# A change to a kernel

A Trainium2 kernel in Tile. Each change is traced through the code before it is run; then its result is given, and at the end why.

## The inputs

From the reference program:

~~~python
kernel_name = 'mk_conv_preact_d2_conv_nhwc128_61e03d'
~~~

The reference program's inputs, by name, type and shape:

~~~text
x: float32 [32, 56, 56, 128]
L0_conv_rpb_table: float32 [169, 4]
L0_conv_w_qkv: float32 [384, 128]
L0_conv_w_proj: float32 [128, 128]
L0_conv_b_proj: float32 [128]
L1_conv_w0: float32 [128, 128, 32]
L1_conv_w1: float32 [128, 128, 32]
L1_conv_W1: float32 [128, 512]
L1_conv_b1: float32 [512]
L1_conv_W2: float32 [512, 128]
L1_conv_b2: float32 [128]
~~~

## The kernel

This version passes the check below. Parts that the changes do not touch are left out, as marked.

~~~python
from contextlib import ExitStack
from itertools import count
import numpy as np
import concourse.bass as bass
import concourse.tile as tile
from concourse import mybir
from concourse._compat import with_exitstack
from concourse.masks import make_identity
F32 = mybir.dt.float32
AF = mybir.ActivationFunctionType
ALU = mybir.AluOpType
AX = mybir.AxisListType
P = 128
S = 56
C = 128
WS = 7
SS = 3
NH = 4
HD = C // NH
WT = WS * WS
NWR = S // WS
RT = WS * S
NT = S * S
NM = 32
FF = 512
NF = FF // P
TC = 2 * S
NCH = NT // TC
NG = NT // (8 * S)
GT = 8 * S
NL = 4 * S
JP = 64
HB = 512
HALVES = (slice(0, P // 2), slice(P // 2, P))
LINE = (slice(0, S), slice(JP, JP + S))
SQRT_S = float(np.sqrt(float(S)))
QS = HD ** (-0.5)
FF_GROUPS = (HB, HB, HB, HB, HB, 320, 256)
FF_AT = (8, 9, 10, 12, 13, 14, 15)
KB = 32
CONV_BEGIN = NWR + 3
TURNED_BY_PE = 2 * NWR
@with_exitstack
def swin_fourier_kernel(
    ctx: ExitStack,
    tc: tile.TileContext,
    x: bass.AP,
# ... lines 48 to 57 left out
    shift_mask: bass.AP,
    group_avg: bass.AP,
    dct: bass.AP,
    idct_w: bass.AP,
    idct_h: bass.AP,
    out: bass.AP,
):
    nc = tc.nc
    NB = x.shape[0]
    const = ctx.enter_context(tc.tile_pool(name="const", bufs=1))
    big = ctx.enter_context(tc.tile_pool(name="big", bufs=1))
    work = ctx.enter_context(tc.tile_pool(name="work", bufs=2))
    small = ctx.enter_context(tc.tile_pool(name="small", bufs=2))
    psum = ctx.enter_context(tc.tile_pool(name="psum", bufs=2, space=bass.MemoryType.PSUM))
    dram = ctx.enter_context(tc.tile_pool(name="dram", bufs=2, space=bass.MemoryType.DRAM))
    def bank(tag, bufs):
        return psum.tile([P, HB], F32, tag=tag, name=tag, bufs=bufs)
    turns = count()
    attn_banks = [bank(f"pa{i}", 1) for i in range(4)]
    for t in attn_banks:
        nc.vector.memset(t, 0.0)
    def attn_bank():
        return attn_banks[next(turns) % 4]
    conv_turns = count()
    conv_banks = [bank(f"pc{i}", 1) for i in range(4)]
    def conv_bank():
        return conv_banks[next(conv_turns) % 4]
    def chunks_of(t, b, n0, n1):
        tok = t[b].rearrange("h w c -> (h w) c")
        wrap = (S - SS) // 2
        def rows(a, e, t0):
            part = tok[t0 : t0 + (e - a) * TC].rearrange("(n r p) c -> r p n c", r=2, p=S)
            for r, ps in enumerate(LINE):
                yield a, e, ps, part[r]
        if n0 < wrap:
            e = min(n1, wrap)
            yield from rows(n0, e, SS * S + n0 * TC)
        if n0 <= wrap < n1:
            yield wrap, wrap + 1, LINE[0], t[b, S - 1].unsqueeze(1)
            yield wrap, wrap + 1, LINE[1], t[b, 0].unsqueeze(1)
        if n1 > wrap + 1:
            a = max(n0, wrap + 1)
            yield from rows(a, n1, (2 * a + SS) % S * S)
    def halved(dst, lhsT, rhs, start=True, stop=True):
        for p in range(0, dst.shape[0], P // 2):
            ps = slice(p, min(p + P // 2, dst.shape[0]))
            nc.tensor.matmul(dst[ps], lhsT=lhsT[:, ps], rhs=rhs, start=start, stop=stop)
    def load_tokens(im, i):
        n0, n1 = WS * i // 2, WS * (i + 1) // 2
        t = xr_sb[i % 2]
        for a, e, p, src in chunks_of(x, im.b, n0, n1):
            nc.sync.dma_start(t[p, a - n0 : e - n0], src)
        im.xr[i] = t
    def add_bias(im, i):
        n = WS * (i + 1) // 2 - WS * i // 2
        piece = im.xr[i][:, :n]
        nc.gpsimd.tensor_tensor(
            piece, piece, bproj.unsqueeze(1).to_broadcast([P, n, C]), ALU.add
        )
    HW = S // 2
    y_of = [big.tile([P, NM * S + JP - S], F32, tag=f"y{k}", name=f"y{k}") for k in range(2)]
    def load_quarter(b, k, u):
        if b > 1:
            t = work.tile([P, HW, KB], F32, tag="xin", name="xin", bufs=1)
        else:
            t = y_of[k][:, : S * KB].rearrange("p (w c) -> p w c", w=S)
            t = t[:, u * HW : (u + 1) * HW]
        rows = slice(k * (S - KB), k * (S - KB) + KB)
        for cb in range(C // KB):
            cs = slice(cb * KB, (cb + 1) * KB)
            queue = nc.scalar if b == 0 and cb % 2 else nc.sync
            queue.dma_start(t[cs], x[b, rows, u * HW : (u + 1) * HW, cs])
        return t
    xins = {}
    for k in range(2):
        for u in range(2):
            xins[0, k, u] = load_quarter(0, k, u)
    x1 = big.tile([P, NCH, C], F32, tag="x1", name="x1")
    xr_sb = [big.tile([P, 4, C], F32, tag=f"xr{i}", name=f"xr{i}") for i in range(2)]
    oT_sb = [big.tile([P, 2 * RT + JP - S], F32, tag=f"oT{i}", name=f"oT{i}") for i in range(2)]
    for t in xr_sb:
        nc.gpsimd.memset(t, 0.0)
    for t in oT_sb:
        nc.gpsimd.memset(t[:, 2 * RT :], 0.0)
    for t in y_of:
        nc.gpsimd.memset(t[:, NM * S :], 0.0)
    valid = const.tile([P, 1], F32, tag="valid", name="valid")
    nc.gpsimd.memset(valid, 0.0)
    for ps in LINE:
        nc.gpsimd.memset(valid[ps], 1.0)
    FIRST = ("wqkv", "bproj")
    def const_load(shape, src, name):
        t = const.tile(shape, F32, tag=name, name=name)
        (nc.scalar if name in FIRST else nc.sync).dma_start(t, src)
        return t
    wqkv = const_load([P, 3 * C], w_qkv_t, "wqkv")
    wproj = const_load([P, C], w_proj_t, "wproj")
    bproj = const_load([P, C], b_proj.partition_broadcast(P), "bproj")
    rpb = work.tile([P, 4, C], F32, tag="zT", name="rpb").rearrange("p n c -> p (n c)")
    rpb = rpb[:, : NH * WT].rearrange("p (h y x) -> p h y x", h=NH, y=WS)
    nc.vector.memset(rpb, 0.0)
    span = 2 * WS - 1
    with nc.allow_non_contiguous_dma(reason="relative position bias, once"):
        cols = work.tile([P, 4, C], F32, tag="zT", name="rpb_cols").rearrange("p n c -> p (n c)")
        cols = cols[:WS, : NH * span * WS].rearrange("p (h y x) -> p h y x", h=NH, y=span)
        for ix in range(WS):
            src = bass.AP(
                rpb_rev.tensor, rpb_rev.offset + WS - 1 - ix, [[span, NH * span], [1, WS]]
            )
            nc.gpsimd.dma_start(
                cols[ix : ix + 1].rearrange("p h y x -> p (h y) x"), src.unsqueeze(0)
            )
        for iy in range(WS):
            nc.gpsimd.dma_start(
                rpb[iy * WS : (iy + 1) * WS], cols[:, :, WS - 1 - iy : span - iy]
            )
    nc.gpsimd.dma_start(rpb[JP : JP + WT], rpb[0:WT])
    mask_sb = work.tile([P, 4, C], F32, tag="res", name="mask").rearrange("p n c -> p (n c)")
    mask_sb = mask_sb[:, : 4 * WT].rearrange("p (r k j) -> p r k j", r=2, k=2)
    nc.vector.memset(mask_sb, 0.0)
    for hh in range(2):
        rows = slice(hh * JP, hh * JP + WT)
        for k, src in enumerate((shift_mask[:, 0, 0:WT], shift_mask[:, 2, JP : JP + WT])):
            nc.gpsimd.dma_start(mask_sb[rows, :, k], src.rearrange("r p j -> p r j"))
    NP = NWR // 2
    bm = const.tile([P, 2, 2, NP, 2, WT], F32, tag="bm", name="bm")
    nc.gpsimd.memset(bm, 0.0)
    rpb_f = rpb.rearrange("p (t u) y x -> p t u (y x)", u=2)
    def bias_and_mask(engine, r, t, half):
        rows = slice(half * JP, half * JP + WT)
        for k, p0, p1 in ((0, 0, NP - half), (1, NP - half, NP)):
            for p in range(p0, p1):
                engine.tensor_tensor(
                    bm[rows, r, t, p],
                    rpb_f[rows, t],
                    mask_sb[rows, r, k].unsqueeze(1).to_broadcast([WT, 2, WT]),
                    ALU.add,
                )
    with nc.allow_non_contiguous_dma(reason="constant, once"):
        every = group_avg.rearrange("p (g c) -> p g c", c=4)[:, :, 0]
        gavg = const_load([P, C // 4], every, "gavg")
    dct_w = const.tile([P, NM, 2], F32, tag="dct_w", name="dct_w")
    dct_h = const.tile([P, NM, 2], F32, tag="dct_h", name="dct_h")
    dct_k = dct.rearrange("p (k q) -> p k q", q=2)
    for ps in LINE:
        r = ps.start
        nc.sync.dma_start(dct_w[ps], dct_k[:S])
        nc.sync.dma_start(dct_h[r : r + S - SS], dct_k[SS:S])
        nc.sync.dma_start(dct_h[r + S - SS : r + S], dct_k[:SS])
    idctw = const.tile([P, 2 * S], F32, tag="idctw", name="idctw")
    idcth = const.tile([P, S, 2], F32, tag="idcth", name="idcth")
    nc.gpsimd.memset(idctw, 0.0)
    nc.gpsimd.memset(idcth, 0.0)
    def back_weights(li):
        with nc.allow_non_contiguous_dma(reason="constant, once"):
            for blk in range(4 * li, 4 * li + 4):
                ls = slice(blk * NM // 2, (blk + 1) * NM // 2)
                modes = slice(blk // 2 * NM + blk % 2, (blk // 2 + 1) * NM, 2)
                nc.sync.dma_start(idctw[ls], idct_w[modes, li * 2 * S : (li + 1) * 2 * S])
                src = idct_h.rearrange("p (h r) -> p h r", r=4)[modes, :, 2 * li : 2 * li + 2]
                nc.sync.dma_start(idcth[ls, : S - SS], src[:, SS:])
                nc.sync.dma_start(idcth[ls, S - SS :], src[:, :SS])
    w1sb = const.tile([P, NM, C], F32, tag="w1sb", name="w1sb")
    w0sb = const.tile([P, NM, C], F32, tag="w0sb", name="w0sb")
    def mix_weights(k):
        dst, src = ((w1sb, w1), (w0sb, w0))[k // 4]
        m = slice(k % 4 * NM // 4, (k % 4 + 1) * NM // 4)
        nc.sync.dma_start(dst[:, m], src[:, m])
    wff1 = const.tile([P, FF], F32, tag="wff1", name="wff1")
    b1sb = const.tile([P, NF], F32, tag="b1sb", name="b1sb")
    wff2 = const.tile([P, NF, C], F32, tag="wff2", name="wff2")
    b2sb = const.tile([P, C], F32, tag="b2sb", name="b2sb")
    b2half = const.tile([P, JP], F32, tag="b2half", name="b2half")
    def ff_weights():
        nc.sync.dma_start(wff1, W1)
        nc.sync.dma_start(b1sb, b1.rearrange("(f p) -> p f", p=P))
        nc.sync.dma_start(wff2, W2.rearrange("(f p) o -> p f o", p=P))
        nc.sync.dma_start(b2sb, b2.partition_broadcast(P))
        for hs in HALVES:
            nc.sync.dma_start(b2half[hs], b2[hs].partition_broadcast(JP))
    mhalf = const.tile([P, 1], F32, tag="mhalf", name="mhalf")
    nc.gpsimd.memset(mhalf, -0.5)
    gmean = const.tile([P, JP], F32, tag="gmean", name="gmean")
    nc.gpsimd.memset(gmean, 0.0)
    for ps in LINE:
        nc.gpsimd.memset(gmean[ps], 1.0 / (4 * NT))
    ident = work.tile([P, HB], F32, tag="hid", name="ident", bufs=NF)[:, :P]
    make_identity(nc, ident)
    k_sb = big.tile([P, 2, NWR, WT], F32, tag="k", name="k")
    heads = const.tile([P, 2], F32, tag="heads", name="heads")
    nc.vector.memset(heads, 0.0)
    for h in range(NH):
        nc.vector.memset(heads[h * HD : (h + 1) * HD, h % 2 : h % 2 + 1], 1.0)
    q_sb = big.tile([P, RT + JP - WT], F32, tag="q", name="q")
    nc.gpsimd.memset(q_sb, 0.0)
    v_sb = [big.tile([P, NP, C], F32, tag=f"v{i}", name=f"v{i}") for i in range(3)]
    AT = NH * NP * WT
    a_ends = [big.tile([P, AT + JP - WT], F32, tag=f"a{i}", name=f"a{i}") for i in range(2)]
    a_sb = [t[:, :AT].rearrange("p (t w j) -> p t w j", t=NH, w=NP) for t in a_ends]
    for t in a_ends:
        nc.gpsimd.memset(t[:, AT:], 0.0)
    def attn_buffer(r):
        return a_sb[r % 3 if r < TURNED_BY_PE + 2 else r % 2]
    blocks = [
        big.tile([P, 2, NH * NP, KB], F32, tag=f"blocks{i}", name=f"blocks{i}") for i in range(2)
    ]
    for t in blocks:
        nc.gpsimd.memset(t, 0.0)
    class Image:
        pass
    def image_begin(b):
        im = Image()
        im.b = b
        im.half, im.xw, im.xr, im.eT = {}, {}, {}, {}
        return im
    ROWS = (KB, KB + SS)
    def turn_quarter(im, k, u):
        slot = WS * ROWS[k]
        if u == 0:
            im.half[k] = big.tile(
                [P, NWR * WS * ROWS[1] + JP - WT], F32, tag="xw", name="xw", bufs=3
            )
            nc.vector.memset(im.half[k][:, NWR * slot : NWR * slot + JP - WT], 0.0)
        slots = im.half[k][:, : NWR * slot].rearrange("p (j h s) -> p s j h", j=NWR, s=WS)
        slots = slots[:, :, :, :KB]
        xin = xins.pop((im.b, k, u)).rearrange("p (m s) c -> p s m c", s=WS)
        m0, m1 = u * NP, (u + 1) * NP
        nc.vector.transpose(slots[:, : WS - SS, m0:m1], xin[:, SS:])
        if u == 0:
            nc.vector.transpose(slots[:, WS - SS :, NWR - 1], xin[:, :SS, 0])
            nc.vector.transpose(slots[:, WS - SS :, : NP - 1], xin[:, :SS, 1:])
        else:
            nc.vector.transpose(slots[:, WS - SS :, m0 - 1 : m1 - 1], xin[:, :SS])
        im.first = (SS * WS, WS * WS)
        windows = im.half[k][:, : NWR * slot].rearrange("p (j t) -> p j t", j=NWR)
        for i in range(NP):
            t0 = im.first[k] + i * WT
            im.xw[NP * k + i] = windows[:, :, t0 : t0 + WT]
    def copy_wrap(im, copy):
        a, b = (
            t[:, : NWR * WS * n].rearrange("p (j h s) -> p j h s", j=NWR, s=WS)
            for t, n in zip((im.half[0], im.half[1]), ROWS)
        )
        copy(b[:, :, KB:], a[:, :, :SS])
    def row_stats(im, i):
        if i == 0:
            im.st = small.tile([P, NWR, 6], F32, tag="st0", name="st0", bufs=2)
        nc.vector.bn_stats(im.st[:, i], im.xw[i])
    stat = const.tile([P, C // 4], F32, tag="stat", name="stat")
    nc.vector.memset(stat, 0.0)
    def image_norm(im):
        GR = C // 16
        def average(out, src):
            sums = small.tile([P, GR], F32, tag="gsums", name="gsums", bufs=2)
            nc.vector.tensor_reduce(
                sums, src.rearrange("p (g c) -> p g c", c=4), axis=AX.X, op=ALU.add
            )
            nc.vector.tensor_scalar(
                out.rearrange("p (g c) -> p g c", c=4),
                sums.unsqueeze(2).to_broadcast([P, GR, 4]),
                0.25,
                None,
                ALU.mult,
            )
        nc.vector.bn_aggr(stat[:, 0:2], im.st)
        turned = small.tile([P, 32], F32, tag="turned", name="turned", bufs=1)
        nc.vector.transpose(turned, stat)
        mean = small.tile([P, 2, 32], F32, tag="gmeans", name="gmeans", bufs=1)
# ... lines 326 to 330 left out
        back = small.tile([P, 2, 32], F32, tag="back", name="back", bufs=2)
# ... lines 332 to 335 left out
        im.mean = small.tile([P, 1], F32, tag="mean0", name="mean0")
        nc.vector.tensor_scalar(im.mean, gm, -1.0, None, ALU.mult)
        ve = small.tile([P, 1], F32, tag="ve", name="ve")
# ... lines 339 to 341 left out
        rstd = small.tile([P, 1], F32, tag="rstd0", name="rstd0")
        nc.gpsimd.tensor_tensor(rstd, ve, mhalf, ALU.pow)
        im.w = work.tile([P, 3 * C], F32, tag="wn", name="wn")
        im.bias = small.tile([P, 5], F32, tag="bqkv", name="bqkv")
        yield
        nb = small.tile([P, 1], F32, tag="nb0", name="nb0")
# ... lines 348 to 351 left out
        yield
        pb = attn_bank()
        halved(pb[:, 0:1], wqkv[:, 2 * C :], nb)
        nc.vector.tensor_copy(im.bias[:, 2:3], pb[:, 0:1])
        yield
    def product_of(im, i, part):
        p = attn_bank()
        w = im.w[:, part * C : (part + 1) * C]
        halved(p[:, :RT].rearrange("p (j t) -> p j t", t=WT), w, im.xw[i])
        if i == 0:
            halved(p[:, RT : RT + 1], w, im.mean)
        return p
    def attn_q(im, i):
        pq = product_of(im, i, 0)
        if i == 0:
            nc.scalar.mul(im.bias[:, 0:1], pq[:, RT : RT + 1], QS)
        nc.scalar.activation(
            q_sb[:, :RT], pq[:, :RT], AF.Identity, bias=im.bias[:, 0:1], scale=QS
        )
    def attn_k(im, i):
        pk = product_of(im, i, 1)
        if i == 0:
            for u in range(2):
                nc.scalar.mul(
                    im.bias[:, 3 + u : 4 + u], pk[:, RT : RT + 1], heads[:, u : u + 1]
                )
        for u in range(2):
            nc.scalar.activation(
                k_sb[:, u],
                pk[:, :RT].rearrange("p (w j) -> p w j", j=WT),
                AF.Identity,
                bias=im.bias[:, 3 + u : 4 + u],
                scale=heads[:, u : u + 1],
            )
    def attn_v(im, i, r):
        pv = attn_bank()
        for w in range(NWR):
            t0 = w * WS * ROWS[i // NP] + im.first[i // NP] + i % NP * WT
            nc.tensor.matmul(
                pv[HALVES[w % 2], w // 2 * C : (w // 2 + 1) * C],
                lhsT=im.half[i // NP][:, t0 : t0 + JP],
                rhs=im.w[:, 2 * C : 3 * C],
                start=True,
                stop=True,
            )
        nc.scalar.copy(v_sb[r % 3].rearrange("j p c -> j (p c)"), pv)
    def attn_scores(im, i, r):
        q, a = q_sb, attn_buffer(r)
        ps = [attn_bank(), attn_bank()]
        for pr in range(NP):
            for hp in range(2):
# ... lines 403 to 419 left out
    def attn_max(r):
        a3 = attn_buffer(r).rearrange("p t w j -> p (t w) j")
        mx = small.tile([P, 2 * NWR], F32, tag="mx", name="mx")
        nc.vector.tensor_reduce(mx, a3, axis=AX.X, op=ALU.max)
        nc.gpsimd.tensor_tensor(
            a3, a3, mx.unsqueeze(2).to_broadcast([P, 2 * NWR, WT]), ALU.subtract
        )
    def attn_exp(r):
        a2 = attn_buffer(r).rearrange("p t w j -> p (t w j)")
        nc.scalar.activation(a2, a2, AF.Exp)
    def attn_recip(r):
        a3 = attn_buffer(r).rearrange("p t w j -> p (t w) j")
        sm = small.tile([P, 2 * NWR], F32, tag="sm", name="sm")
        nc.vector.tensor_reduce(sm, a3, axis=AX.X, op=ALU.add)
        rs = small.tile([P, 2 * NWR], F32, tag="rs", name="rs")
        nc.vector.reciprocal(rs, sm)
        return rs
# ... lines 437 to 448 left out
        for to, src, k, kb in halves:
# ... lines 450 to 456 left out
    def attn_transpose(im, i, r):
        eT = work.tile([P, NH * NP, JP], F32, tag="eT", name="eT")
# ... lines 459 to 477 left out
        im.eT[i] = eT
    def attn_values(im, i, r, both=False):
# ... lines 480 to 483 left out
        HALF = RT // 2
# ... lines 485 to 520 left out
    def attn_project(im, i):
        if i == 0:
            im.scr = dram.tile([S, S, C], F32, tag="scr", name="scr", bufs=2)
        oT = im.oT
        n0, n1 = WS * i // 2, WS * (i + 1) // 2
        base = i // 2 * WS
# ... lines 527 to 545 left out
        for r, ps in enumerate(LINE):
            nc.sync.dma_start(dst[r], piece[ps])
    def attn_sums(im, i):
        n0, n1 = WS * i // 2, WS * (i + 1) // 2
        piece = x1[:, n0:n1]
        if i == 0:
            im.part = small.tile([P, 4, 2, C // 4], F32, tag="part", name="part", bufs=1)
            im.tot = small.tile([P, 2, C // 4], F32, tag="tot", name="tot")
        nc.vector.tensor_reduce(
            im.part[:, i % 4, 0],
            piece.rearrange("p n (g c) -> p g n c", c=4),
            axis=AX.XY,
            op=ALU.add,
        )
    def attn_squares(im, i):
        n0, n1 = WS * i // 2, WS * (i + 1) // 2
        piece = x1[:, n0:n1]
        im.sq = im.xr.pop(i)[:, : n1 - n0]
        if NWR * im.b + i < CONV_BEGIN:
            im.sq = work.tile([P, HB], F32, tag="hid", name="sq", bufs=NF)
            im.sq = im.sq.rearrange("p (n c) -> p n c", c=C)[:, : n1 - n0]
            nc.gpsimd.tensor_tensor(im.sq, piece, piece, ALU.mult)
        else:
            nc.scalar.activation(im.sq, piece, AF.Square, scale=valid)
    def sum_squares(im, i):
        nc.vector.tensor_reduce(
            im.part[:, i % 4, 1],
            im.sq.rearrange("p n (g c) -> p g n c", c=4),
            axis=AX.XY,
            op=ALU.add,
        )
    def add_sums(im, i):
        if i:
            nc.gpsimd.tensor_tensor(
                im.tot, im.part[:, 0] if i == 1 else im.tot, im.part[:, i % 4], ALU.add
            )
    def fourier_stats(im):
# ... lines 583 to 589 left out
        own = small.tile([P, 2, C // 4], F32, tag="own", name="own", bufs=1)
# ... lines 591 to 598 left out
        ms = small.tile([P, 2], F32, tag="ms", name="ms")
        nc.vector.tensor_reduce(ms, own, axis=AX.X, op=ALU.add)
        yield
        nvar = small.tile([P, 1], F32, tag="nm2", name="nm2")
# ... lines 603 to 610 left out
        ve = small.tile([P, 1], F32, tag="ve1", name="ve1")
        nc.gpsimd.tensor_scalar(ve, nvar, -1.0, 1e-5, ALU.mult, ALU.add)
        rstd = small.tile([P, 1], F32, tag="rstd1", name="rstd1")
        nc.gpsimd.tensor_tensor(rstd, ve, mhalf, ALU.pow)
        im.rstd = rstd
        yield
        shift = small.tile([P, 1], F32, tag="shift", name="shift")
# ... lines 618 to 620 left out
        im.shift = shift
        yield
    CH = 7
# ... lines 624 to 629 left out
        py = [conv_bank(), conv_bank()]
# ... lines 631 to 644 left out
        im.py[width, h] = py
    def turn_modes(im, width, h, r):
        p = im.py[width, h][r]
        t = work.tile([P, 4, C], F32, tag="z", name="modes", bufs=4)
        t = t.rearrange("p k c -> p (k c)")[:, : 2 * CH * KB]
        nc.vector.transpose(t, p[:, : 2 * CH * KB])
        im.modes.setdefault((width, h), []).append(t)
    def scale_modes(im, width, h, r):
        y = y_of[width][:, : NM * S].rearrange("p (k h n r) -> p h r n k", k=NM, h=2, r=2)[:, h]
        t = im.modes[width, h][r]
        nc.scalar.mul(y[:, r], t.rearrange("p (n k) -> p n k", k=NM), im.rstd)
    def shift_modes(im, width):
        y = y_of[width][:, :S]
        nc.scalar.activation(y, y, AF.Identity, bias=im.shift)
    def load_columns(im, h):
        t = work.tile([P, 2 * CH, C], F32, tag="htok", name="htok", bufs=1)
        src = im.scr.rearrange("h (n r) c -> r h n c", r=2)
        for r, ps in enumerate(LINE):
            nc.sync.dma_start(t[ps], src[r, :, 2 * CH * h : 2 * CH * (h + 1)])
        im.cols[h] = t
    def mix(im, width, g):
        wmix = w0sb if width else w1sb
        y = y_of[width]
        if g == 0:
            im.zscr[width] = dram.tile([S, 2, NM // 2, C], F32, tag="zscr", name="zscr", bufs=3)
# ... lines 670 to 680 left out
        z = work.tile([P, 4, C], F32, tag="z", name="z", bufs=4)
# ... lines 682 to 686 left out
    LINES = [(l, min(16, S - l)) for l in range(0, S, 16)]
    def load_modes(im, width, g):
        l0, n = LINES[g]
        zT = work.tile([P, 4, C], F32, tag="zT", name="zT", bufs=2)
        nc.sync.dma_start(
            zT[:, : n // 4],
            im.zscr[width][l0 : l0 + n].rearrange("(m r) u k c -> (r u k) m c", r=4),
        )
        im.zT[width, g] = zT
    def modes_back(im, width, g):
        if not width and g == 0:
            im.xf = big.tile([P, S, S], F32, tag="xf", name="xf", bufs=2)
# ... lines 699 to 713 left out
        im.px[width, g] = px
# ... lines 715 to 728 left out
    def ff_in(im, g):
        t0, n = sum(FF_GROUPS[:g]), FF_GROUPS[g]
# ... lines 731 to 733 left out
        res = work.tile([P, 4, C], F32, tag="res", name="res")
# ... lines 735 to 740 left out
        im.res = res
        im.hid = []
        for f in range(NF):
            ph = conv_bank()
            halved(ph[:, :n], wff1[:, f * P : (f + 1) * P], xff[:, t0 : t0 + n])
            hf = work.tile([P, HB], F32, tag="hid", name="hid", bufs=NF)
            nc.scalar.activation(hf[:, :n], ph[:, :n], AF.Relu, bias=b1sb[:, f : f + 1])
            im.hid.append(hf)
    def ff_bias(im, g):
        k, last = FF_GROUPS[g] // P, FF_GROUPS[g] % P
        nc.gpsimd.tensor_tensor(
            im.res[:, :k],
            im.res[:, :k],
            b2sb.unsqueeze(1).to_broadcast([P, k, C]),
            ALU.add,
        )
        if last:
            part = im.res[:, k, :JP]
            nc.gpsimd.tensor_tensor(part, part, b2half, ALU.add)
    def ff_out(im, g):
        t0, n = sum(FF_GROUPS[:g]), FF_GROUPS[g]
# ... lines 762 to 816 left out
    images = {}
    def row(r):
        return (images[r // NWR], r % NWR) if 0 <= r < NB * NWR else (None, 0)
    def fourier(cycle):
        b, c = divmod(cycle - CONV_BEGIN, NWR)
        return [(images[b - k], c + k * NWR) for k in (1, 0) if 0 <= b - k < NB]
    def back_groups(c):
        if c in (5, 6, 7):
            return [(c == 7, (c + 1) % 2 * 2 + j) for j in range(2)]
        return [(True, c // 2 - 3)] if c in (10, 12) else []
    def load_back(cycle):
        for im, c in fourier(cycle):
            for width, g in back_groups(c):
                load_modes(im, width, g)
    def start_stats(im):
        im.stats = fourier_stats(im)
        im.cols, im.zT, im.zscr = {}, {}, {}
        im.py, im.modes, im.px = {}, {}, {}
        next(im.stats)
    def load_first(cycle):
        for im, c in fourier(cycle):
            if c == 0:
                load_columns(im, 0)
    def divide(cycle):
        if row(cycle - 1)[0]:
            attn_divide(cycle - 1, attn_recip(cycle - 1))
    def turn(cycle):
        im, i = row(cycle - 2)
        if im:
            attn_transpose(im, i, cycle - 2)
    def next_tokens(cycle):
        im, i = row(cycle - 2)
        if im:
            load_tokens(im, i)
    def tokens_bias(cycle):
        im, i = row(cycle - 3)
        if im:
            add_bias(im, i)
    def halves_first(cycle):
        begins = [im for im, c in fourier(cycle) if c == 0]
        last, j = row(cycle - 4)
        if cycle % NWR == NWR - 1:
            norm_step(cycle)
        tokens_bias(cycle)
        im, i = row(cycle)
        behind_short = im and i == NWR - 1
        if behind_short:
            attn_q(im, i)
            attn_exp(cycle - 1)
        if cycle == CONV_BEGIN or (cycle - 1) % NWR not in EARLY:
            divide(cycle)
        if last and cycle > CONV_BEGIN:
            attn_sums(last, j)
        next_quarter(cycle)
        if im:
            if not behind_short:
                attn_q(im, i)
            attn_k(im, i)
            if i == NWR - 2:
                wrap_rows(cycle)
        late = im and i in LATE_SQUARES
        if last and cycle > CONV_BEGIN and not late:
            attn_squares(last, j)
            sum_squares(last, j)
        if not late:
            next_tokens(cycle)
        if cycle % NWR == 0:
            norm_step(cycle)
        for im, c in fourier(cycle):
            if c in FF_AT:
                ff_in(im, FF_AT.index(c))
        for im in begins:
            start_stats(im)
    def behind_max(cycle):
        if cycle % NWR == NWR - 1:
            norm_step(cycle)
        turn(cycle)
        for im, c in fourier(cycle):
            if c == 0:
                next(im.stats, None)
            if c in FF_AT:
                ff_bias(im, FF_AT.index(c))
        last, j = row(cycle - 4)
        if last and j < NWR - 1:
            add_sums(last, j)
        next_groups(cycle)
    def has_ff(cycle):
        return any(c in FF_AT for _, c in fourier(cycle))
    def half_columns(cycle, rest=False):
        for im, c in fourier(cycle):
            if rest and c != 3:
                continue
            if c == 3:
                for g in range(2):
                    mix(im, False, g + 2 * rest)
            elif c in (4, 5):
                for g in (2 * c - 8, 2 * c - 7):
                    mix(im, True, g)
    def quarters(cycle):
        def back():
            for im, c in fourier(cycle):
                for width, g in back_groups(c):
                    modes_back(im, width, g)
                    if c < 8:
                        fetch_back(im, width, g)
        if not has_ff(cycle):
            back()
        im, i = row(cycle)
        if im:
            attn_scores(im, i, cycle)
        if has_ff(cycle):
            back()
    def eighths(cycle):
        im, i = row(cycle - 3)
        if im:
            attn_values(im, i, cycle - 3, cycle % NWR in VALUES_BY_ACT)
            if row(cycle)[0] and cycle % NWR in LATE_SQUARES:
                attn_squares(*row(cycle - 4))
        for im, c in fourier(cycle):
            if c == 0:
                for h in range(2):
                    transform(im, True, h)
                    for r in range(2):
                        turn_modes(im, True, h, r)
                next(im.stats)
            if c == 1:
                for r in range(2):
                    scale_modes(im, True, 1, r)
                shift_modes(im, True)
            if c in (1, 2):
                transform(im, False, c - 1)
                if c == 1:
                    load_columns(im, 1)
    def last_fetch(cycle):
        for im, c in fourier(cycle):
            if c > 8:
                for width, g in back_groups(c):
                    fetch_back(im, width, g)
    def columns_turn(cycle, r):
        for im, c in fourier(cycle):
            if c in (1, 2):
                turn_modes(im, False, c - 1, r)
    def scale_first(cycle, r):
        for im, c in fourier(cycle):
            if c == 0 and r == 0:
                for k in range(2):
                    scale_modes(im, True, 0, k)
            elif c in (1, 2):
                scale_modes(im, False, c - 1, r)
                if (c, r) == (2, 1):
                    shift_modes(im, False)
    def norm_step(cycle):
        b = (cycle + 1) // NWR
        if b < NB:
            im = images[b]
            if not hasattr(im, "norm"):
                im.norm = image_norm(im)
            next(im.norm)
# ... lines 975 to 990 left out
    def next_quarter(cycle):
        b, quarter, late, _ = next_steps(cycle)
        if quarter:
            turn_quarter(images[b], *quarter)
        if late and (b, *late) not in xins:
            xins[(b, *late)] = load_quarter(b, *late)
    def wrap_rows(cycle):
        b = next_steps(cycle)[0]
        if b < NB:
            copy_wrap(images[b], nc.scalar.copy)
    def next_groups(cycle):
        b, _, late, rows = next_steps(cycle)
        if late:
            turn_quarter(images[b], *late)
        for j in rows:
            row_stats(images[b], j)
    def last_out(cycle):
        for im, c in fourier(cycle):
            if c in FF_AT:
                ff_out(im, FF_AT.index(c))
    EARLY = (0, 3, 4, 5, 7)
    VALUES_BY_ACT = (3, 6, 7)
    LATE_SQUARES = (6, 7)
    def halves_last(cycle):
        im, i = row(cycle)
        if im:
            attn_v(im, i, cycle)
        scale_first(cycle, 0)
        if has_ff(cycle):
            half_columns(cycle)
        half_columns(cycle, True)
        load_back(cycle + 1)
        next_begin(cycle)
        if cycle % NWR == NWR - 1:
            norm_step(cycle)
        if row(cycle)[0] and cycle % NWR != NWR - 2:
            attn_exp(cycle)
        scale_first(cycle, 1)
        if row(cycle)[0] and cycle % NWR in EARLY:
            divide(cycle + 1)
        im, j = row(cycle - 3)
        if im:
            last_out(cycle)
            attn_project(im, j)
    def next_begin(cycle):
        b, quarter, _, _ = next_steps(cycle + 1)
        if quarter:
            if quarter == (0, 0):
                images[b] = image_begin(b)
            if (b, *quarter) not in xins:
                xins[(b, *quarter)] = load_quarter(b, *quarter)
    def first_rows(cycle):
        im, i = row(cycle)
        im3, i3 = row(cycle - 3)
        if cycle > 3:
            next_tokens(cycle)
        if im:
            attn_q(im, i)
            attn_k(im, i)
        if cycle == NWR:
            norm_step(cycle)
        last, j = row(cycle - 4)
        if last:
            attn_sums(last, j)
        if cycle >= NWR:
            next_quarter(cycle)
        if cycle:
            attn_exp(cycle - 1)
        if im3:
            attn_values(im3, i3, cycle - 3, True)
        tokens_bias(cycle)
        if im:
            attn_scores(im, i, cycle)
            attn_max(cycle)
        if last:
            attn_squares(last, j)
            sum_squares(last, j)
            add_sums(last, j)
        divide(cycle)
        turn(cycle)
        if im3:
            attn_project(im3, i3)
        if cycle in (0, NWR - 1):
            norm_step(cycle)
        if im:
            attn_v(im, i, cycle)
        if cycle == 0:
            for half in range(2):
                bias_and_mask(nc.vector, 1, 1, half)
        next_begin(cycle)
        if cycle < NWR:
            next_quarter(cycle)
        if cycle == NWR - 2:
            wrap_rows(cycle)
        next_groups(cycle)
        if cycle == NWR - 2:
            for _ in range(2):
                norm_step(NWR - 1)
        if cycle in (3, 5):
            back_weights(cycle // 2 - 1)
        if cycle == 6:
            ff_weights()
        if cycle == CONV_BEGIN - 1:
            attn_sums(im3, i3)
            attn_squares(im3, i3)
            sum_squares(im3, i3)
            attn_exp(cycle)
    ET = mybir.EngineType
    with tc.manual_schedule(engines={ET.PE, ET.Activation, ET.DVE, ET.Pool}):
        with tc.manual_schedule(engines={ET.SP}):
            images[0] = image_begin(0)
            for k in range(2):
                for u in range(2):
                    turn_quarter(images[0], k, u)
                if k:
                    copy_wrap(images[0], nc.vector.tensor_copy)
                for u in range(2):
                    xins[1, k, u] = load_quarter(1, k, u)
                for i in range(NP * k, NP * k + NP):
                    row_stats(images[0], i)
            for i in range(2):
                load_tokens(images[0], i)
            for m in range(8):
                mix_weights(m)
            for _ in range(3):
                norm_step(-1)
            for r, t in ((0, 0), (0, 1), (1, 0)):
                for half in range(2):
                    bias_and_mask(nc.vector, r, t, half)
            extra = big.tile([P, S, S], F32, tag="xf", name="a_extra", bufs=2)
            extra = extra.rearrange("p r w -> p (r w)")[:, : AT + JP - WT]
            nc.gpsimd.memset(extra[:, AT:], 0.0)
            a_ends.append(extra)
            a_sb.append(extra[:, :AT].rearrange("p (t w j) -> p t w j", t=NH, w=NP))
            for cycle in range(CONV_BEGIN):
                first_rows(cycle)
        for cycle in range(CONV_BEGIN, NB * NWR + CONV_BEGIN + FF_AT[-1] - NWR + 1):
            halves_first(cycle)
            if not row(cycle - 3)[0]:
                eighths(cycle)
                for r in range(2):
                    columns_turn(cycle, r)
                behind_max(cycle)
                half_columns(cycle)
                half_columns(cycle, True)
                scale_first(cycle, 0)
                scale_first(cycle, 1)
                load_first(cycle)
                last_out(cycle)
                quarters(cycle)
                last_fetch(cycle)
                load_back(cycle + 1)
                continue
            if not has_ff(cycle):
                half_columns(cycle)
            eighths(cycle)
            early = any(c == 10 for _, c in fourier(cycle))
            if early:
                columns_turn(cycle, 0)
            quarters(cycle)
            if row(cycle)[0]:
                attn_max(cycle)
            if not early:
                columns_turn(cycle, 0)
            columns_turn(cycle, 1)
            last_fetch(cycle)
            if row(cycle)[0] and cycle % NWR in LATE_SQUARES:
                sum_squares(*row(cycle - 4))
                next_tokens(cycle)
            behind_max(cycle)
            load_first(cycle)
            halves_last(cycle)
def _constants():
    inner, edge = np.zeros(WS, np.int64), (np.arange(WS) >= WS - SS).astype(np.int64)
    mask = np.zeros((2, 3, P, WT), np.float32)
    for r, rows in enumerate((inner, edge)):
        for s in range(3):
            for half in range(2):
                cols = edge if (s == 2 and half == 1) else inner
                region = (2 * rows[:, None] + cols[None, :]).reshape(-1)
                m = np.where(region[:, None] != region[None, :], -100.0, 0.0)
                mask[r, s, half * JP : half * JP + WT] = m
    gavg = np.kron(np.eye(C // 4), np.full((4, 4), 0.25)).astype(np.float32)
    n = np.arange(S)
    d = np.cos(np.pi * (n[None, :] + 0.5) * np.arange(NM)[:, None] / S) * np.sqrt(2.0 / S)
    d[0] = np.sqrt(1.0 / S)
    two, four = np.eye(2), np.eye(4)
    dct = np.einsum("rq,kw->rwkq", two, d).reshape(TC, 2 * NM)
    idct_w = np.einsum("rq,kw->rkqw", four, d).reshape(4 * NM, NL)
    idct_h = np.einsum("rq,kh->rkhq", four, d).reshape(4 * NM, NL)
    out = {"shift_mask": mask, "group_avg": gavg, "dct": dct}
    out |= {"idct_w": idct_w, "idct_h": idct_h}
    return {k: np.ascontiguousarray(v, dtype=np.float32) for k, v in out.items()}
def kernel(**inputs):
    import concourse.bacc as _bacc
# ... lines 1186 to 1203 left out
    for name, a in given.items():
        a = np.ascontiguousarray(a)
        arrays[f"in_{name}_dram"] = a
        args.append(
            nc.dram_tensor(
                f"in_{name}_dram", a.shape, mybir.dt.from_np(a.dtype), kind="ExternalInput"
            ).ap()
        )
    args.append(nc.dram_tensor("out_0_dram", x.shape, F32, kind="ExternalOutput").ap())
    with tile.TileContext(nc) as tc:
        swin_fourier_kernel(tc, *args)
    r = _run(nc, [arrays], core_ids=[0])
    return r.results[0]["out_0_dram"]
~~~

## The check

Each version is built for the chip and then run in the instruction-level simulator with its race detector on. The run must end, and the outputs must be finite and agree with the reference within bounds. A version can fail by a data race, a semaphore race, a deadlock, NaN or inf, wrong values, a read of memory that it has not written, or a refusal by the build. The simulator fills memory that was never written with NaN and refuses most reads of bytes that still belong to an earlier tile. Tile gives a tile its slot at its first write; tiles of one tag take their slots in the order in which the code first writes them, while other ready work may be reordered; a deadlock over slots is found when the kernel is built.

## Change 1, to the kernel above

~~~diff
--- before.py
+++ after.py
@@ -72,6 +72,10 @@
     dram = ctx.enter_context(tc.tile_pool(name="dram", bufs=2, space=bass.MemoryType.DRAM))
     def bank(tag, bufs):
         return psum.tile([P, HB], F32, tag=tag, name=tag, bufs=bufs)
+    ET = mybir.EngineType
+    ctx.enter_context(tc.manual_schedule(engines={ET.PE, ET.Activation, ET.DVE, ET.Pool}))
+    in_order = ctx.enter_context(ExitStack())
+    in_order.enter_context(tc.manual_schedule(engines={ET.SP}))
     turns = count()
     attn_banks = [bank(f"pa{i}", 1) for i in range(4)]
     for t in attn_banks:
@@ -125,13 +129,37 @@
         rows = slice(k * (S - KB), k * (S - KB) + KB)
         for cb in range(C // KB):
             cs = slice(cb * KB, (cb + 1) * KB)
-            queue = nc.scalar if b == 0 and cb % 2 else nc.sync
-            queue.dma_start(t[cs], x[b, rows, u * HW : (u + 1) * HW, cs])
+            nc.sync.dma_start(t[cs], x[b, rows, u * HW : (u + 1) * HW, cs])
         return t
+    turned_in = work.tile([P, 4, C], F32, tag="z", name="turned_in", bufs=4)
+    turned_in = turned_in.rearrange("p n c -> p (n c)")[:, :S]
+    nc.gpsimd.memset(turned_in, 0.0)
+    for part, base in (
+        (turned_in[:, : S - SS], -SS),
+        (turned_in[:, : S - SS], -SS - JP),
+        (turned_in[:, S - SS :], 0),
+        (turned_in[:, S - SS :], -JP),
+    ):
+        nc.gpsimd.affine_select(
+            out=part,
+            in_=part,
+            compare_op=ALU.not_equal,
+            fill=1.0,
+            base=base,
+            pattern=[[-1, part.shape[1]]],
+            channel_multiplier=1,
+        )
+    NQ = NCH // 4
+    def lines_of(p):
+        t = y_of[p // 2][:, : 2 * NQ * C].rearrange("p (n c) -> p n c", c=C)
+        return t[:, p % 2 * NQ : (p % 2 + 1) * NQ]
+    def load_lines(p):
+        for a, e, ps, src in chunks_of(x, 0, NQ * p, NQ * (p + 1)):
+            queue = nc.sync if ps == LINE[0] else nc.scalar
+            queue.dma_start(lines_of(p)[ps, a - NQ * p : e - NQ * p], src)
     xins = {}
-    for k in range(2):
-        for u in range(2):
-            xins[0, k, u] = load_quarter(0, k, u)
+    for p in range(4):
+        load_lines(p)
     x1 = big.tile([P, NCH, C], F32, tag="x1", name="x1")
     xr_sb = [big.tile([P, 4, C], F32, tag=f"xr{i}", name=f"xr{i}") for i in range(2)]
     oT_sb = [big.tile([P, 2 * RT + JP - S], F32, tag=f"oT{i}", name=f"oT{i}") for i in range(2)]
@@ -167,11 +195,13 @@
             nc.gpsimd.dma_start(
                 cols[ix : ix + 1].rearrange("p h y x -> p (h y) x"), src.unsqueeze(0)
             )
-        for iy in range(WS):
-            nc.gpsimd.dma_start(
-                rpb[iy * WS : (iy + 1) * WS], cols[:, :, WS - 1 - iy : span - iy]
-            )
-    nc.gpsimd.dma_start(rpb[JP : JP + WT], rpb[0:WT])
+    def place_rpb():
+        with nc.allow_non_contiguous_dma(reason="relative position bias, once"):
+            for iy in range(WS):
+                nc.sync.dma_start(
+                    rpb[iy * WS : (iy + 1) * WS], cols[:, :, WS - 1 - iy : span - iy]
+                )
+            nc.sync.dma_start(rpb[JP : JP + WT], rpb[0:WT])
     mask_sb = work.tile([P, 4, C], F32, tag="res", name="mask").rearrange("p n c -> p (n c)")
     mask_sb = mask_sb[:, : 4 * WT].rearrange("p (r k j) -> p r k j", r=2, k=2)
     nc.vector.memset(mask_sb, 0.0)
@@ -193,17 +223,19 @@
                     mask_sb[rows, r, k].unsqueeze(1).to_broadcast([WT, 2, WT]),
                     ALU.add,
                 )
-    with nc.allow_non_contiguous_dma(reason="constant, once"):
-        every = group_avg.rearrange("p (g c) -> p g c", c=4)[:, :, 0]
-        gavg = const_load([P, C // 4], every, "gavg")
+    gavg = const.tile([P, C // 4], F32, tag="gavg", name="gavg")
     dct_w = const.tile([P, NM, 2], F32, tag="dct_w", name="dct_w")
     dct_h = const.tile([P, NM, 2], F32, tag="dct_h", name="dct_h")
-    dct_k = dct.rearrange("p (k q) -> p k q", q=2)
-    for ps in LINE:
-        r = ps.start
-        nc.sync.dma_start(dct_w[ps], dct_k[:S])
-        nc.sync.dma_start(dct_h[r : r + S - SS], dct_k[SS:S])
-        nc.sync.dma_start(dct_h[r + S - SS : r + S], dct_k[:SS])
+    def dct_weights():
+        dct_k = dct.rearrange("p (k q) -> p k q", q=2)
+        for ps in LINE:
+            r = ps.start
+            nc.sync.dma_start(dct_w[ps], dct_k[:S])
+            nc.sync.dma_start(dct_h[r : r + S - SS], dct_k[SS:S])
+            nc.sync.dma_start(dct_h[r + S - SS : r + S], dct_k[:SS])
+        with nc.allow_non_contiguous_dma(reason="constant, once"):
+            every = group_avg.rearrange("p (g c) -> p g c", c=4)[:, :, 0]
+            nc.sync.dma_start(gavg, every)
     idctw = const.tile([P, 2 * S], F32, tag="idctw", name="idctw")
     idcth = const.tile([P, S, 2], F32, tag="idcth", name="idcth")
     nc.gpsimd.memset(idctw, 0.0)
@@ -261,8 +293,9 @@
     blocks = [
         big.tile([P, 2, NH * NP, KB], F32, tag=f"blocks{i}", name=f"blocks{i}") for i in range(2)
     ]
-    for t in blocks:
-        nc.gpsimd.memset(t, 0.0)
+    def clear_blocks():
+        for t in blocks:
+            nc.gpsimd.memset(t, 0.0)
     class Image:
         pass
     def image_begin(b):
@@ -271,13 +304,43 @@
         im.half, im.xw, im.xr, im.eT = {}, {}, {}, {}
         return im
     ROWS = (KB, KB + SS)
+    def half_begin(im, k):
+        slot = WS * ROWS[k]
+        im.half[k] = big.tile(
+            [P, NWR * WS * ROWS[1] + JP - WT], F32, tag="xw", name="xw", bufs=3
+        )
+        nc.vector.memset(im.half[k][:, NWR * slot : NWR * slot + JP - WT], 0.0)
+    def half_windows(im, k):
+        im.first = (SS * WS, WS * WS)
+        windows = im.half[k][:, : NWR * WS * ROWS[k]].rearrange("p (j t) -> p j t", j=NWR)
+        for i in range(NP):
+            t0 = im.first[k] + i * WT
+            im.xw[NP * k + i] = windows[:, :, t0 : t0 + WT]
+    def turn_lines(im, p):
+        k = p // 2
+        slots = im.half[k][:, : NWR * WS * ROWS[k]]
+        slots = slots.rearrange("p (j h s) -> p h j s", j=NWR, s=WS)
+        banks = [(conv_bank, attn_bank)[k]() for _ in range(2)]
+        for n in range(NQ):
+            for r, ps in enumerate(LINE):
+                nc.tensor.matmul(
+                    banks[r][:, n * S : (n + 1) * S],
+                    lhsT=lines_of(p)[ps, n],
+                    rhs=turned_in[ps],
+                    start=True,
+                    stop=True,
+                )
+        for r, t in enumerate(banks):
+            h = 2 * NQ * p + r + (SS if k == 0 else WS - S // 2)
+            nc.scalar.copy(
+                slots[:, h : h + 2 * NQ - 1 : 2],
+                t[:, :RT].rearrange("p (n j s) -> p n j s", n=NQ, s=WS),
+            )
+            nc.vector.bn_stats(im.st[:, 2 * p + r], t[:, :RT])
     def turn_quarter(im, k, u):
         slot = WS * ROWS[k]
         if u == 0:
-            im.half[k] = big.tile(
-                [P, NWR * WS * ROWS[1] + JP - WT], F32, tag="xw", name="xw", bufs=3
-            )
-            nc.vector.memset(im.half[k][:, NWR * slot : NWR * slot + JP - WT], 0.0)
+            half_begin(im, k)
         slots = im.half[k][:, : NWR * slot].rearrange("p (j h s) -> p s j h", j=NWR, s=WS)
         slots = slots[:, :, :, :KB]
         xin = xins.pop((im.b, k, u)).rearrange("p (m s) c -> p s m c", s=WS)
@@ -288,11 +351,7 @@
             nc.vector.transpose(slots[:, WS - SS :, : NP - 1], xin[:, :SS, 1:])
         else:
             nc.vector.transpose(slots[:, WS - SS :, m0 - 1 : m1 - 1], xin[:, :SS])
-        im.first = (SS * WS, WS * WS)
-        windows = im.half[k][:, : NWR * slot].rearrange("p (j t) -> p j t", j=NWR)
-        for i in range(NP):
-            t0 = im.first[k] + i * WT
-            im.xw[NP * k + i] = windows[:, :, t0 : t0 + WT]
+        half_windows(im, k)
     def copy_wrap(im, copy):
         a, b = (
             t[:, : NWR * WS * n].rearrange("p (j h s) -> p j h s", j=NWR, s=WS)
@@ -1095,71 +1154,77 @@
             attn_squares(im3, i3)
             sum_squares(im3, i3)
             attn_exp(cycle)
-    ET = mybir.EngineType
-    with tc.manual_schedule(engines={ET.PE, ET.Activation, ET.DVE, ET.Pool}):
-        with tc.manual_schedule(engines={ET.SP}):
-            images[0] = image_begin(0)
-            for k in range(2):
-                for u in range(2):
-                    turn_quarter(images[0], k, u)
-                if k:
-                    copy_wrap(images[0], nc.vector.tensor_copy)
-                for u in range(2):
-                    xins[1, k, u] = load_quarter(1, k, u)
-                for i in range(NP * k, NP * k + NP):
-                    row_stats(images[0], i)
-            for i in range(2):
-                load_tokens(images[0], i)
-            for m in range(8):
-                mix_weights(m)
-            for _ in range(3):
-                norm_step(-1)
-            for r, t in ((0, 0), (0, 1), (1, 0)):
-                for half in range(2):
-                    bias_and_mask(nc.vector, r, t, half)
-            extra = big.tile([P, S, S], F32, tag="xf", name="a_extra", bufs=2)
-            extra = extra.rearrange("p r w -> p (r w)")[:, : AT + JP - WT]
-            nc.gpsimd.memset(extra[:, AT:], 0.0)
-            a_ends.append(extra)
-            a_sb.append(extra[:, :AT].rearrange("p (t w j) -> p t w j", t=NH, w=NP))
-            for cycle in range(CONV_BEGIN):
-                first_rows(cycle)
-        for cycle in range(CONV_BEGIN, NB * NWR + CONV_BEGIN + FF_AT[-1] - NWR + 1):
-            halves_first(cycle)
-            if not row(cycle - 3)[0]:
-                eighths(cycle)
-                for r in range(2):
-                    columns_turn(cycle, r)
-                behind_max(cycle)
-                half_columns(cycle)
-                half_columns(cycle, True)
-                scale_first(cycle, 0)
-                scale_first(cycle, 1)
-                load_first(cycle)
-                last_out(cycle)
-                quarters(cycle)
-                last_fetch(cycle)
-                load_back(cycle + 1)
-                continue
-            if not has_ff(cycle):
-                half_columns(cycle)
+    images[0] = image_begin(0)
+    images[0].st = small.tile([P, NWR, 6], F32, tag="st0", name="st0", bufs=2)
+    for k in range(2):
+        half_begin(images[0], k)
+        edge = images[0].half[k][:, : NWR * WS * ROWS[k]]
+        edge = edge.rearrange("p (j t) -> p j t", j=NWR)
+        nc.vector.memset(edge[:, :, : SS * WS], 0.0)
+        if k == 0:
+            nc.vector.memset(edge[:, :, (KB - 1) * WS :], 0.0)
+        for p in (2 * k, 2 * k + 1):
+            turn_lines(images[0], p)
+        half_windows(images[0], k)
+    place_rpb()
+    for k in range(2):
+        for u in range(2):
+            xins[1, k, u] = load_quarter(1, k, u)
+    for i in range(2):
+        load_tokens(images[0], i)
+    for m in range(8):
+        mix_weights(m)
+    dct_weights()
+    for _ in range(3):
+        norm_step(-1)
+    clear_blocks()
+    for r, t in ((0, 0), (0, 1), (1, 0)):
+        for half in range(2):
+            bias_and_mask(nc.vector, r, t, half)
+    extra = big.tile([P, S, S], F32, tag="xf", name="a_extra", bufs=2)
+    extra = extra.rearrange("p r w -> p (r w)")[:, : AT + JP - WT]
+    nc.gpsimd.memset(extra[:, AT:], 0.0)
+    a_ends.append(extra)
+    a_sb.append(extra[:, :AT].rearrange("p (t w j) -> p t w j", t=NH, w=NP))
+    for cycle in range(CONV_BEGIN):
+        first_rows(cycle)
+    in_order.close()
+    for cycle in range(CONV_BEGIN, NB * NWR + CONV_BEGIN + FF_AT[-1] - NWR + 1):
+        halves_first(cycle)
+        if not row(cycle - 3)[0]:
             eighths(cycle)
-            early = any(c == 10 for _, c in fourier(cycle))
-            if early:
-                columns_turn(cycle, 0)
+            for r in range(2):
+                columns_turn(cycle, r)
+            behind_max(cycle)
+            half_columns(cycle)
+            half_columns(cycle, True)
+            scale_first(cycle, 0)
+            scale_first(cycle, 1)
+            load_first(cycle)
+            last_out(cycle)
             quarters(cycle)
-            if row(cycle)[0]:
-                attn_max(cycle)
-            if not early:
-                columns_turn(cycle, 0)
-            columns_turn(cycle, 1)
             last_fetch(cycle)
-            if row(cycle)[0] and cycle % NWR in LATE_SQUARES:
-                sum_squares(*row(cycle - 4))
-                next_tokens(cycle)
-            behind_max(cycle)
-            load_first(cycle)
-            halves_last(cycle)
+            load_back(cycle + 1)
+            continue
+        if not has_ff(cycle):
+            half_columns(cycle)
+        eighths(cycle)
+        early = any(c == 10 for _, c in fourier(cycle))
+        if early:
+            columns_turn(cycle, 0)
+        quarters(cycle)
+        if row(cycle)[0]:
+            attn_max(cycle)
+        if not early:
+            columns_turn(cycle, 0)
+        columns_turn(cycle, 1)
+        last_fetch(cycle)
+        if row(cycle)[0] and cycle % NWR in LATE_SQUARES:
+            sum_squares(*row(cycle - 4))
+            next_tokens(cycle)
+        behind_max(cycle)
+        load_first(cycle)
+        halves_last(cycle)
 def _constants():
     inner, edge = np.zeros(WS, np.int64), (np.arange(WS) >= WS - SS).astype(np.int64)
     mask = np.zeros((2, 3, P, WT), np.float32)
~~~

### Trace

1. Hunks in order.
 - Both `manual_schedule` contexts are entered at the top; SP's sits in `in_order`.
 - `load_quarter` uses only `nc.sync`.
 - New `turned_in` (tag `z`, 4 bufs) is filled by four `affine_select`s.
 - `lines_of`/`load_lines` place image 0 in the `y0`/`y1` tiles.
 - The `rpb` placement becomes `place_rpb` on SP.
 - `gavg`, `dct_w`, `dct_h` are loaded in `dct_weights`.
 - The memset of `blocks` moves into `clear_blocks`.
 - `half_begin`, `half_windows` and `turn_lines` (PE, banks `pc0-3`, `pa0-3`) appear.
 - The main body is dedented, image 0 is built by `turn_lines`, and `in_order.close()` follows the first rows.

2. Does the line load stay inside `y`? NCH = 3136/112 = 28, so NQ = 7. `2 * NQ * C` = 1792 elements, and the tile has 32*56+8 = 1800. Piece p takes half p%2 of tile p//2, 896 elements. The GpSimd memset covers 1792 onward, disjoint.
 First trip p=0: `rows(0, 7, 3*56)` gives [56, 7, 128] for lines 0 and 1, source rows 3+2n+r. Last trip p=3, n 21..27: wrap = 26, so 21..25 come from `rows`, 26 from rows 55 and 0, and 27 starts at (54+3)%56 = 1. Offsets 0..5, 5..6 and 6..7 fill all seven places. Chunk n, line r therefore holds shifted row 2n+r.

3. Do unwritten partitions 56-63 and 120-127 get read? The matmul takes `lhsT=lines_of(p)[ps, n]` and `rhs=turned_in[ps]`, with `ps` 0:56 or 64:120, exactly the loaded partitions. Nothing else reads these tiles before `load_quarter(1, ...)` rewrites all 128 partitions of the 1792 columns.

4. The turning matrix. The memset zeros 56 columns. With `base=-SS` and pattern -1, the predicate is p - 3 - col; where it is zero, 1.0 is filled, so p = col+3 for columns 0..52. `-SS - JP` does this for p = 67..119. The last two put p = 0..2 and 64..66 at columns 53..55. Each 56-row half is thus the rotation w = (col+3) mod 56. The selects run on GpSimd over SBUF, and Tile tracks their mutual dependency and PE's read.

5. Matmul legality. K=56 starts at partition 0 or 64, M=128, N=56 and output columns n*56..; the last ends at 392 of 512. Could two row tiles write one bank together? The Trainium skill's PSUM page says that different row tiles may not access one bank at the same time and that software must prevent it. Here `banks[r]` gives line 0 and line 1 different banks, so each bank takes one row tile only: p=0 uses pc0/pc1, p=1 pc2/pc3, p=2 pa0/pa1, p=3 pa2/pa3. Later users of a bank follow the copies and statistics that read it, since Tile orders an overwrite behind its readers.

6. Seven `start=True` matmuls share each bank. Does a later clear spoil earlier columns? The same skill page says `first_mm` clears bits and not data; nothing accumulates here, so the earlier columns stand. All 128 partitions of columns 0..391 are written, and only those are read. The `pa` memset precedes the `pa` matmuls and is tracked.

7. ACT's `copy` and DVE's `bn_stats` both read one bank. Unsynchronised reads by two engines would collide. The printed tiles are one PSUM tensor per bank, and Tile serialises any same-bank pair of different engines within a tensor. Closed.

8. Destination rows. k=0: h = 14p + r + 3; p=0 gives 3,5,..,15 and 4,..,16; p=1 gives 17..29 and 18..30. The slot has 32 rows, so 3..30 are filled. k=1: h = 14p + r - 21; p=2 begins at 7; p=3, r=1 begins at 22 with stop 35, last row 34 of 35. Shifted row 28 goes to row 7, and `im.first` is 21 and 49 elements, i.e. rows 3 and 7. Column j*7+s goes to (j, s). The values match the old layout, where slot row 3 held x row 3 and, for k=1, row 7 held x row 31.

9. Rows left over: k=0 rows 0-2 and 31 are zeroed; k=1 rows 0-2 are zeroed, and rows 3-6 are never written. Does `attn_v`, which reads 64 elements for a 49-element window, reach them? For k=1, i=3 the window starts at 49+147 = 196, ends at 245 = the slot's end, and overruns 15 elements into rows 0-2 of the next slot, below 21. The last slot ends in the 15-element tail memset by `half_begin`. For k=0, i=3: 168+64 = 232, that is row 31 and 8 elements of the next slot, all zeroed; last w reaches 1800 against a tail to 1807. Middle windows overrun into the following window's written rows. `product_of` reads windows only. Rows 3-6 stay unread in the printed code; `copy_wrap` no longer runs for image 0, and `wrap_rows` takes the image from `next_steps`, which is left out.

10. Statistics: `im.st[:, 2*p+r]` covers indices 0..7, each 392 elements, as many as an old window row. `bn_aggr` thus sees equal counts over the same pixels. `st` is allocated before use, with `row_stats` skipped for image 0.

11. Moved definitions. `gavg` is written by `dct_weights` before `norm_step(-1)` in code order; the `image_norm` lines that may use it are partly left out, but all follow. `rpb` is complete after `place_rpb`, before `bias_and_mask`. Inside it, `rpb[JP:]` reads `rpb[0:WT]` on the same queue; the DMA page says queue order alone is not enough, but Tile places the semaphore wait. `blocks` is cleared before cycle 0. The closures' `cols`, `span`, `lines_of` and `turned_in` keep their bindings; `place_rpb` makes its own `iy`.

12. Can in-order queues lock? SP: lines, constants, `place_rpb` (needs GpSimd's `cols` DMAs and DVE's memset, both earlier), `load_quarter(1)` (needs PE's reads of the lines), tokens, weights. PE needs lines and `turned_in`; ACT's line loads and `wqkv` precede its copies; DVE's memsets precede its `bn_stats`. Every wait points backward in code order. Slots: `zT` holds `rpb` and `cols`; both end before `load_modes`. `turned_in` ends after the last `turn_lines`, and three more `z` slots exist. `xw` order is image 0's two halves, then image 1's, as before. `in_order.close()` leaves the inner context first, so nesting holds.

13. Space: no new tag or larger tile appears. Operands: the ACT copy reads PSUM and writes fp32 SBUF with three free dims; legal.

14. Forecast: no fault survives. The riskiest new access is `attn_v`'s overrun in the partially written image 0 halves, closed by `edge[:, :, : SS * WS]` and the `(KB - 1) * WS` memset. The residual risk lies in the left-out `next_steps` and `image_norm` lines. A pass is expected.

Verdict before the run: it passes the check (chance of passing: 86 in 100).

### Result

The version passed the check. It also gave the right result on a Trainium2 chip.

## Why change 1 passed

A near version read memory that it had not written, or went out of bounds:

~~~text
RuntimeError: Attempt to read data for sbuf tensor xw_201 (id: 49) accessed memory that's partially uninitialized
~~~

From that version to this one:

~~~diff
--- before.py
+++ after.py
@@ -1160,6 +1160,8 @@
         half_begin(images[0], k)
         edge = images[0].half[k][:, : NWR * WS * ROWS[k]]
-        edge = edge.rearrange("p (j t) -> p j t", j=NWR)[:, :, : SS * WS]
-        nc.vector.memset(edge, 0.0)
+        edge = edge.rearrange("p (j t) -> p j t", j=NWR)
+        nc.vector.memset(edge[:, :, : SS * WS], 0.0)
+        if k == 0:
+            nc.vector.memset(edge[:, :, (KB - 1) * WS :], 0.0)
         for p in (2 * k, 2 * k + 1):
             turn_lines(images[0], p)
~~~

The easiest place to break is the read past a window in `attn_v`: `lhsT=im.half[i // NP][:, t0 : t0 + JP]` takes 64 elements where a window has 49. For image 0, k=0, the slot is 7 × 32 = 224 elements and the fourth window starts at 21 + 3 × 49 = 168, so the read runs to 232. It covers row 31 (217 to 223) and 8 elements of the next slot.

`turn_lines` fills only rows 3 to 30 of that half. The earlier `turn_quarter` turned all 32 rows, which covered row 31. Here `nc.vector.memset(edge[:, :, (KB - 1) * WS :], 0.0)` covers it, the memset of the first `SS * WS` = 21 elements covers the next slot, and the 15-element tail covers the last slot (1800 against 1807).

The near version differs only by that row-31 memset. Its message, a read of a partly uninitialized `xw` tensor, does not name the instruction; the read in `attn_v` is the likely one. For k=1 the window ends at 196 + 49 = 245, the slot's own end, and the 15 extra elements fall in the next slot's zeroed rows or, after the last slot, in the zeroed tail, so no such memset is needed. The deciding rule, that unwritten bytes may as a rule not be read, comes from the check and the message.

The trace in hindsight. The forecast was right, and step 9 decided it: it followed the 64-element read to row 31 and found that row zeroed; step 14 named the memset that the near version lacks. The counts hold on recount: chunks 21 to 27 fill seven places, h ends at 30 and 34, the reads end at 232 and 1800, and eight groups of 392 feed the statistics. Step 9 left `wrap_rows` and rows 3 to 6 partly to the unprinted `next_steps`, and step 11 left the use of `gavg` to unprinted lines; the pass settles both for the check. The in-order queues of step 12 and the bank sharing of steps 5 to 7 ran clean in the simulator, and the chip also gave the right result.

To carry over. When a new producer fills a buffer with fewer rows than the old one, compare its written rows with the widest later read, including reads that run past the useful window, and find the write that covers each leftover row.
